# Separate buffers, rings and look-aheads for the row-major and transposed x, with per-step indices merged into one wider table on the sync queue

A Trainium2 kernel in raw Bass, reviewed for correctness before it was run.

## The reference

~~~python
import numpy as np
import jax
import jax.numpy as jnp
def _softmax(x, axis=-1):
    return jax.nn.softmax(x, axis=axis)
def _gelu(x):
    return jax.nn.gelu(x, approximate=True)
def _silu(x):
    return jax.nn.silu(x)
def _sigmoid(x):
    return jax.nn.sigmoid(x)
def _layernorm(x, axis=-1, eps=1e-05):
    m = jnp.mean(x, axis=axis, keepdims=True)
    v = jnp.var(x, axis=axis, keepdims=True)
    return (x - m) / jnp.sqrt(v + eps)
def _scatter_add(tgt, idx, src, axis=0):
    return tgt.at[idx].add(src)
def _segment_sum(src, seg, n):
    return jax.ops.segment_sum(src, seg, n)
kernel_name = 'mk_adaln_ffn_d1_seqx_r2_3c370b'
def setup_inputs(seed: int=0):
    np.random.seed(seed)
    _w = jnp.asarray
    def _rec_inputs():
        import jax
        import jax.numpy as jnp
        _rk = jax.random.key(seed)
        x = -0.0003929 + 0.9999 * jax.random.normal(jax.random.fold_in(_rk, 1), (128, 128, 512), jnp.float32)
        _lenS = 128 - jax.random.randint(jax.random.fold_in(_rk, 7), (128,), 0, max(1, 128 // 4) + 1, jnp.int32)
        _lenS2 = 128 - jax.random.randint(jax.random.fold_in(_rk, 8), (128,), 0, max(1, 128 // 4) + 1, jnp.int32)
        itok_B_0_63 = jax.random.randint(jax.random.fold_in(_rk, 11), (128,), 0, 64, jnp.int32)
        return (x, itok_B_0_63)
    x, itok_B_0_63 = _rec_inputs()
    def _L0_cond_setup():
        import jax, jax.numpy as jnp
        import numpy as np
        NUM_CATEGORIES = 64
        INPUT_DIM = 512
        HIDDEN_DIM = 512
        B = 128
        S = 64
        key = jax.random.key(seed)
        kx, kc, kw = jax.random.split(key, 3)
        x = jax.random.normal(kx, (B, S, INPUT_DIM), dtype=jnp.float32)
        cat_ids = jax.random.randint(kc, (B,), 0, NUM_CATEGORIES, dtype=jnp.int32)
        W = 0.02 * jax.random.normal(kw, (NUM_CATEGORIES, INPUT_DIM, HIDDEN_DIM), dtype=jnp.float32)
        b = jnp.zeros((NUM_CATEGORIES, HIDDEN_DIM), dtype=jnp.float32)
        return {'x': x, 'cat_ids': cat_ids, 'W': W, 'b': b}
    _L0_cond_all = _L0_cond_setup()
    _L0_cond_in = {k: v for k, v in _L0_cond_all.items() if k in ('W', 'b')}
    del _L0_cond_all
    def _L0_ffn_setup():
        import jax, jax.numpy as jnp
        import numpy as np
        EPS = 1e-08
        key = jax.random.key(seed)
        kx, kw = jax.random.split(key)
        x = jax.random.normal(kx, (8, 2048, 512), dtype=jnp.float32)
        weight = jax.random.normal(kw, (512, 512), dtype=jnp.float32) * (1.0 / np.sqrt(512))
        return {'x': x, 'weight': weight}
    _L0_ffn_all = _L0_ffn_setup()
    _L0_ffn_in = {k: v for k, v in _L0_ffn_all.items() if k in ('weight',)}
    del _L0_ffn_all
    return {'x': x, 'itok_B_0_63': itok_B_0_63, 'L0_cond_W': _L0_cond_in['W'], 'L0_cond_b': _L0_cond_in['b'], 'L0_ffn_weight': _L0_ffn_in['weight']}
def reference(x, itok_B_0_63, L0_cond_W, L0_cond_b, L0_ffn_weight):
    import jax
    import jax.numpy as jnp
    def _L0_cond_ref(x, cat_ids, W, b):
        import jax, jax.numpy as jnp
        import numpy as np
        NUM_CATEGORIES = 64
        INPUT_DIM = 512
        HIDDEN_DIM = 512
        B = 128
        S = 64
        selected_W = W[cat_ids]
        selected_b = b[cat_ids]
        out = jnp.einsum('bsd,bdh->bsh', x, selected_W) + selected_b[:, None, :]
        return out
    def _L0_ffn_ref(x, weight):
        import jax, jax.numpy as jnp
        import numpy as np
        EPS = 1e-08
        w_scale = jnp.mean(jnp.abs(weight)) + EPS
        u = weight / w_scale
        w_quant = u + jax.lax.stop_gradient(jnp.clip(jnp.round(u), -1.0, 1.0) - u)
        a_scale = jnp.max(jnp.abs(x), axis=-1, keepdims=True) + EPS
        z = jnp.clip(x / a_scale * 127.0, -128.0, 127.0)
        a_quant = z + jax.lax.stop_gradient(jnp.round(z) - z)
        y = jnp.einsum('bsi,oi->bso', a_quant, w_quant)
        y = y * (w_scale * a_scale / 127.0)
        return y
    x = x + _L0_ffn_ref(_L0_cond_ref(x, itok_B_0_63, L0_cond_W, L0_cond_b), L0_ffn_weight)
    return x
_drawn_inputs = setup_inputs
def setup_inputs(seed=0):
    import zlib
    import numpy as np
    out = dict(_drawn_inputs(seed))
    spreads = {'L0_cond_b': (0.0, 0.1)}
    factors = {}
    for name, (base, spread) in spreads.items():
        noise = np.random.default_rng([zlib.crc32(name.encode()), seed]).standard_normal(out[name].shape)
        drawn = base * np.exp(spread * noise) if base else spread * noise
        out[name] = jnp.asarray(drawn.astype(out[name].dtype))
    for name, factor in factors.items():
        out[name] = (out[name] * factor).astype(out[name].dtype)
    return out
~~~

## The kernel before

This version passed the check below.

~~~python
import concourse.bass as bass
from concourse import mybir
from contextlib import ExitStack
F32 = mybir.dt.float32
F32R = mybir.dt.float32r
BF16 = mybir.dt.bfloat16
I32 = mybir.dt.int32
I16 = mybir.dt.int16
ALU = mybir.AluOpType
ACT = mybir.ActivationFunctionType
AX = mybir.AxisListType
P = 128
EPS = 1e-8
LEVELS = 127.0
HALF_OFFSET = 2.0**14
ROUNDER = 1.5 * 2.0**23 + HALF_OFFSET
NEW, W_OFFSET, BIAS_OFFSET, CATEGORY, COLUMNS = 0, 1, 2, 3, 4
def adaln_ffn(nc, xx, itok, cond_w, cond_b, ffn_t, out):
    B, S, D = out.shape
    C, _, W_FREE = cond_w.shape
    H = cond_b.shape[1]
    O = ffn_t.shape[1] // (H // P)
    KD, KH = D // P, H // P
    assert B == P and S == P and O == D and W_FREE == KD * H
    U = 8
    W_RING, BIAS_RING, XT_RING, Q_RING, STAT_RING = 4, 8, 4, 4, 4
    COND_BANKS, PS_RING = 4, 2
    LO_AHEAD, HI_AHEAD, W_AHEAD, XX_AHEAD = 3, 4, 6, 4
    X_AHEAD, SEED_AHEAD, Y_BEHIND, STORE_BEHIND = 2, 2, 2, 3
    PIECES = 2
    PIECE = W_FREE // PIECES
    BUSY = 12
    ctx = ExitStack()
    with ctx:
        def sb(name, shape, dt=F32):
            return ctx.enter_context(nc.sbuf_tensor("sb_" + name, shape, dt))
        def sem(name):
            return ctx.enter_context(nc.semaphore(name))
        w_raw = sb("w_raw", [P, W_RING * W_FREE])
        w_hi = sb("w_hi", [P, W_RING * W_FREE], F32R)
        w_lo = sb("w_lo", [P, W_RING * W_FREE], F32R)
        bias = sb("bias", [P, BIAS_RING * H])
        x_both = sb("x_both", [P, U, 2 * D])
        xT_hi = sb("xT_hi", [P, XT_RING, D], F32R)
        xT_lo = sb("xT_lo", [P, XT_RING, D], F32R)
        a_rounded = sb("a_rounded", [P, Q_RING, H])
        aT = sb("aT", [P, Q_RING, H], BF16)
        absmax = sb("absmax", [P, STAT_RING])
        a_step = sb("a_step", [P, STAT_RING])
        a_inv = sb("a_inv", [P, STAT_RING])
        y_scale = sb("y_scale", [P, STAT_RING])
        ident = sb("ident", [P, P])
        ident_bf = sb("ident_bf", [P, P], BF16)
        ones = sb("ones", [P, P])
        zeros = sb("zeros", [P, H], BF16)
        rounder = sb("rounder", [P, 1])
        free_index = sb("free_index", [P, P])
        part_index = sb("part_index", [P, 1])
        cat_row_i = sb("cat_row_i", [P, B], I32)
        cat_col_i = sb("cat_col_i", [P, 1], I32)
        cat_row = sb("cat_row", [P, B])
        cat_col = sb("cat_col", [P, 1])
        key_row = sb("key_row", [P, B])
        key_col = sb("key_col", [P, 1])
        key_below = sb("key_below", [P, B])
        cat_below = sb("cat_below", [P, B])
        first_ids = sb("first_ids", [1, 3], I32)
        n_below = sb("n_below", [P, 1])
        rank = sb("rank", [P, 1])
        is_first = sb("is_first", [P, 1], BF16)
        later_cat = sb("later_cat", [P, B], BF16)
        place = sb("place", [P, B], BF16)
        cat_col_bf = sb("cat_col_bf", [P, 1], BF16)
        part_index_bf = sb("part_index_bf", [P, 1], BF16)
        n_cats_below = sb("n_cats_below", [P, 1], I32)
        slots = sb("slots", [P, 2], I32)
        w_offset_col = sb("w_offset_col", [P, 1], BF16)
        bias_offset_col = sb("bias_offset_col", [P, 1], BF16)
        table = sb("table", [1, B, COLUMNS], I32)
        element_table = sb("element_table", [1, B], I32)
        ffn_raw = sb("ffn_raw", [P, KH * O])
        ffn_abs = sb("ffn_abs", [P, KH * O], BF16)
        ffn_sum = sb("ffn_sum", [P, 1])
        w_scale = sb("w_scale", [P, 1])
        w_step = sb("w_step", [P, 1])
        half_up = sb("half_up", [P, 1])
        half_down = sb("half_down", [P, 1])
        ffn_minus = sb("ffn_minus", [P, KH * O], BF16)
        ffnT = sb("ffnT", [P, KH, O], BF16)
        marks = sb("marks", [P, 1])
        def ps(name, dt=F32, n=512):
            return ctx.enter_context(nc.psum_tensor("ps_" + name, [P, n], dt))
        cond_ps = [ps(f"cond{n}") for n in range(COND_BANKS)]
        y_ps = [ps(f"y{n}") for n in range(PS_RING)]
        aT_ps = [ps(f"aT{n}", BF16, 1024) for n in range(PS_RING)]
        cat_row_loaded = sem("cat_row_loaded")
        cat_col_loaded = sem("cat_col_loaded")
        ffn_loaded = sem("ffn_loaded")
        xT0_loaded = sem("xT0_loaded")
        w0_loaded = [sem(f"w0_loaded{k}") for k in range(KD)]
        bias0_loaded = sem("bias0_loaded")
        x_loaded = [sem(f"x_loaded{n}") for n in range(U)]
        w_loaded = [sem(f"w_loaded{n}") for n in range(U)]
        stored = [sem(f"stored{n}") for n in range(U)]
        consts_done = sem("consts_done")
        start_dve = sem("start_dve")
        first_there = sem("first_there")
        placed = sem("placed")
        offsets_there = sem("offsets_there")
        ffn_summed = sem("ffn_summed")
        ffn_sum_mm_done = sem("ffn_sum_mm_done")
        ffn_scaled = sem("ffn_scaled")
        ffn_minus_done = sem("ffn_minus_done")
        ffn_ternary = sem("ffn_ternary")
        table_done = sem("table_done")
        elements_done = sem("elements_done")
        counts_mm_done = sem("counts_mm_done")
        elements_mm_done = sem("elements_mm_done")
        table_mm_done = sem("table_mm_done")
        banks_opened = sem("banks_opened")
        w0_hi_done = sem("w0_hi_done")
        w0_lo_done = sem("w0_lo_done")
        x_taken = sem("x_taken")
        absmax_taken = sem("absmax_taken")
        x_hi_done = sem("x_hi_done")
        x_lo_done = sem("x_lo_done")
        w_hi_done = sem("w_hi_done")
        w_lo_done = sem("w_lo_done")
        bias_seeded = sem("bias_seeded")
        cond_mm_done = sem("cond_mm_done")
        absmax_done = sem("absmax_done")
        a_step_done = sem("a_step_done")
        a_inv_done = sem("a_inv_done")
        y_scale_done = sem("y_scale_done")
        a_rounded_done = sem("a_rounded_done")
        aT_done = sem("aT_done")
        aT_moved = sem("aT_moved")
        y_mm_done = sem("y_mm_done")
        y_done = sem("y_done")
        block = ctx.enter_context(nc.Block())
        def row_of(eng, step, first, n):
            _, values = nc.values_load_multi_w_load_instructions(
                table[0:1, bass.ds(step, 1), first:first + n].rearrange("a s c -> a (s c)"),
                engines=[eng.engine], skip_runtime_bounds_check_because=
                "the table's entries are clamped or ranks among 128 when it is computed")
            return values
        def bounded(eng, value, most):
            return nc.s_assert_within(value, 0, most, skip_runtime_bounds_check_because=
                                      "the table's entries are clamped categories, ranks and slots")
        def element_of(eng, step):
            _, (element,) = nc.values_load_multi_w_load_instructions(
                element_table[0:1, bass.ds(step, 1)], engines=[eng.engine],
                skip_runtime_bounds_check_because="the elements of the table are ranks among 128")
            return bounded(eng, element, B - 1)
        def w_slot(eng, step):
            new, offset = row_of(eng, step, NEW, 2)
            return bounded(eng, new, 1), bounded(eng, offset, (W_RING - 1) * W_FREE)
        def over_steps(eng, body):
            for u in range(U):
                body(0, u, True, False)
            with eng.Fori(1, B // U - 1) as group:
                r0 = eng.snap(group * U)
                for u in range(U):
                    body(r0, u, False, False)
            for u in range(U):
                body(B - U, u, False, True)
        def x_landed(step, n):
            return (step - n) * (16 // U) + 16
        def w_landed(step, n):
            return (step - n) * (32 // U) + (0 if n == 0 else 32)
        @block.sync
        def _(sp):
            sp.dma_start(cat_row_i[:, :], itok.rearrange("(a b) -> a b", a=1).to_broadcast([P, B])).then_inc(cat_row_loaded, 16)
            sp.dma_start(cat_col_i[:, :], itok.rearrange("(p a) -> p a", a=1)).then_inc(cat_col_loaded, 16)
            sp.dma_start(ffn_raw[:, :], ffn_t[:, :]).then_inc(ffn_loaded, 16)
            def store(step, n):
                element = element_of(sp, step)
                sp.wait_ge(y_done, step + 1)
                sp.dma_start(out[bass.ds(element, 1), :, :].rearrange("a s o -> (a s) o"),
                             x_both[:, n, 0:O]).then_inc(stored[n], 16)
            def load_x(element, n):
                sp.dma_start(x_both[:, n, :],
                             xx[bass.ds(element, 1), :, :].rearrange("a s d -> (a s) d")).then_inc(x_loaded[n], 16)
            def load_w(step, n, freed):
                new, w_offset, bias_offset, category = row_of(sp, step, NEW, 4)
                new = bounded(sp, new, 1)
                w_offset = bounded(sp, w_offset, (W_RING - 1) * W_FREE)
                bias_offset = bounded(sp, bias_offset, (BIAS_RING - 1) * H)
                category = bounded(sp, category, C - 1)
                with sp.If(new > 0):
                    if freed is not None:
                        sp.wait_ge(w_lo_done, freed)
                    sp.dma_start(w_raw[:, bass.ds(w_offset, W_FREE)],
                                 cond_w[bass.ds(category, 1), :, :].rearrange("c p f -> (c p) f"),
                                 ).then_inc(w_loaded[n], 16)
                    sp.dma_start(bias[:, bass.ds(bias_offset, H)],
                                 cond_b[bass.ds(category, 1), :].to_broadcast([P, H])).then_inc(w_loaded[n], 16)
                with sp.Else():
                    sp.sem_inc(w_loaded[n], 32)
            sp.wait_ge(first_there, 1)
            _, (category, _, element) = nc.values_load_multi_w_load_instructions(
                first_ids[0:1, 0:3], engines=[sp.engine], skip_runtime_bounds_check_because=
                "a clamped category, and an element among 128")
            element = bounded(sp, element, B - 1)
            category = bounded(sp, category, C - 1)
            sp.dma_start(x_both[:, 0, D:2 * D],
                         xx[bass.ds(element, 1), :, D:2 * D].rearrange("a s d -> (a s) d")).then_inc(xT0_loaded, 16)
            for k in range(KD):
                sp.dma_start(w_raw[:, k * H:(k + 1) * H],
                             cond_w[bass.ds(category, 1), :, k * H:(k + 1) * H].rearrange("c p f -> (c p) f"),
                             ).then_inc(w0_loaded[k], 16)
                if k == 0:
                    sp.dma_start(bias[:, 0:H], cond_b[bass.ds(category, 1), :].to_broadcast([P, H])
                                 ).then_inc(bias0_loaded, 16)
            sp.dma_start(x_both[:, 0, 0:D],
                         xx[bass.ds(element, 1), :, 0:D].rearrange("a s d -> (a s) d")).then_inc(x_loaded[0], 16)
            sp.wait_ge(elements_done, 1)
            load_x(element_of(sp, 1), 1)
            sp.wait_ge(table_done, 1)
            for step in range(1, W_RING):
                load_w(step, step, None)
                if step + 1 < XX_AHEAD:
                    load_x(element_of(sp, step + 1), step + 1)
            for step in range(W_RING, W_AHEAD):
                if step == W_RING:
                    sp.wait_ge(w0_lo_done, KD)
                load_w(step, step, None if step == W_RING else PIECES * (step - W_RING))
            def body(r0, u, first, last):
                r = r0 + u
                if not first or u >= STORE_BEHIND:
                    store(r - STORE_BEHIND, (u - STORE_BEHIND) % U)
                if not last or u + XX_AHEAD < U:
                    n = (u + XX_AHEAD) % U
                    element = element_of(sp, r + XX_AHEAD)
                    if not first or u + XX_AHEAD >= U:
                        sp.wait_ge(stored[n], (r + XX_AHEAD - U - n) * (16 // U) + 16)
                    load_x(element, n)
                if not last or u + W_AHEAD < U:
                    load_w(r + W_AHEAD, (u + W_AHEAD) % U, (r + W_AHEAD - W_RING) * PIECES)
            over_steps(sp, body)
            for u in range(U - STORE_BEHIND, U):
                store(B - U + u, u)
            for n in range(U):
                sp.wait_ge(stored[n], 16 * (B // U))
        @block.gpsimd
        def _(pool):
            pool.memset(ident[:, :], 1.0).then_inc(consts_done, 1)
            pool.memset(ones[:, :], 1.0).then_inc(consts_done, 1)
            pool.memset(rounder[:, :], ROUNDER).then_inc(consts_done, 1)
            pool.iota(free_index[:, :], [[1, P]], base=0, channel_multiplier=0,
                      allow_small_or_imprecise_dtypes=True).then_inc(consts_done, 1)
            pool.iota(part_index[:, :], [[1, 1]], base=0, channel_multiplier=1,
                      allow_small_or_imprecise_dtypes=True).then_inc(consts_done, 1)
            pool.memset(zeros[:, :], 0.0).then_inc(consts_done, 1)
            pool.wait_ge(consts_done, 6)
            pool.affine_select(out=ident[:, :], in_=ident[:, :], compare_op=ALU.is_equal, fill=0.0,
                               base=0, pattern=[[-1, P]], channel_multiplier=1).then_inc(consts_done, 1)
            def split_x(step, n):
                if n == 0 and type(step) is int and step == 0:
                    pool.wait_ge(xT0_loaded, 16)
                else:
                    pool.wait_ge(x_loaded[n], x_landed(step, n))
                    pool.sem_inc(x_taken, 1)
                m = n % XT_RING
                pool.tensor_copy(xT_hi[:, m, :], x_both[:, n, D:2 * D]).then_inc(x_hi_done, 1)
                pool.wait_ge(x_hi_done, step + 1)
                pool.tensor_tensor(xT_lo[:, m, :], x_both[:, n, D:2 * D], xT_hi[:, m, :].bitcast(F32),
                                   ALU.subtract).then_inc(x_lo_done, 1)
            for step in range(X_AHEAD):
                split_x(step, step)
            def body(r0, u, first, last):
                r = r0 + u
                if not last or u + X_AHEAD < U:
                    if not first or u + X_AHEAD >= XT_RING:
                        pool.wait_ge(cond_mm_done, r + X_AHEAD - XT_RING + 1)
                    split_x(r + X_AHEAD, (u + X_AHEAD) % U)
                s = u % STAT_RING
                if first and u == 0:
                    pool.wait_ge(ffn_scaled, 1)
                pool.wait_ge(absmax_done, r + 1)
                pool.sem_inc(absmax_taken, 1)
                pool.tensor_scalar(y_scale[:, s:s + 1], absmax[:, s:s + 1], EPS, w_step[:, 0:1],
                                   ALU.add, ALU.mult).then_inc(y_scale_done, 1)
            over_steps(pool, body)
        @block.scalar
        def _(act):
            def bias_slot(step):
                (bias_offset,) = row_of(act, step, BIAS_OFFSET, 1)
                return bounded(act, bias_offset, (BIAS_RING - 1) * H)
            def seed(bias_offset, n):
                act.activation(cond_ps[n % COND_BANKS][:, :], bias[:, bass.ds(bias_offset, H)],
                               ACT.Copy).then_inc(bias_seeded, 1)
            def split_high(new, offset, step, n):
                with act.If(new > 0):
                    act.wait_ge(w_loaded[n], w_landed(step, n))
                    for piece in range(PIECES):
                        at = offset + piece * PIECE
                        act.activation(w_hi[:, bass.ds(at, PIECE)], w_raw[:, bass.ds(at, PIECE)],
                                       ACT.Copy).then_inc(w_hi_done, 1)
                with act.Else():
                    if type(step) is not int or step > 1:
                        act.wait_ge(w_hi_done, (step - 1) * PIECES)
                    act.sem_inc(w_hi_done, PIECES)
            act.wait_ge(consts_done, 3)
            act.activation(marks[:, 0:1], rounder[:, :], ACT.Abs)
            act.wait_ge(elements_mm_done, 1)
            act.activation(element_table[:, :], y_ps[1][0:1, 0:B], ACT.Copy).then_inc(elements_done, 1)
            act.wait_ge(ffn_loaded, 16)
            act.activation(ffn_abs[:, :], ffn_raw[:, :], ACT.Abs,
                           accum_out=ffn_sum[:, 0:1]).then_inc(ffn_summed, 1)
            for k in range(KD):
                act.wait_ge(w0_loaded[k], 16)
                act.activation(w_hi[:, k * H:(k + 1) * H], w_raw[:, k * H:(k + 1) * H],
                               ACT.Copy).then_inc(w0_hi_done, 1)
                if k == 0:
                    act.wait_ge(banks_opened, COND_BANKS)
                    act.wait_ge(bias0_loaded, 16)
                    seed(0, 0)
            act.wait_ge(table_done, 1)
            for step in range(1, HI_AHEAD):
                new, offset = w_slot(act, step)
                if step < SEED_AHEAD:
                    bias_offset = bias_slot(step)
                split_high(new, offset, step, step)
                if step < SEED_AHEAD:
                    act.wait_ge(w_loaded[step], 32)
                    seed(bias_offset, step)
            def move(step, n, first):
                act.wait_ge(aT_done, step + 1)
                if not first or n >= Q_RING:
                    act.wait_ge(y_mm_done, step - Q_RING + 1)
                act.activation(aT[:, n % Q_RING, :], aT_ps[n % PS_RING][:, 0:H].bitcast(I16), ACT.Copy,
                               bias=-HALF_OFFSET).then_inc(aT_moved, 1)
            def body(r0, u, first, last):
                r = r0 + u
                if not first or u:
                    move(r - 1, (u - 1) % U, first)
                if not first or u >= Q_RING:
                    act.wait_ge(aT_done, r - Q_RING + 1)
                act.wait_ge(a_inv_done, r + 1)
                act.activation(a_rounded[:, u % Q_RING, :], cond_ps[u % COND_BANKS][:, :], ACT.Identity,
                               bias=rounder[:, 0:1], scale=a_inv[:, u % STAT_RING:u % STAT_RING + 1]).then_inc(a_rounded_done, 1)
                if last and u == U - 1:
                    move(r, u, False)
                if not last or u + SEED_AHEAD < U:
                    bias_offset = bias_slot(r + SEED_AHEAD)
                    n = (u + SEED_AHEAD) % U
                    act.wait_ge(w_loaded[n], w_landed(r + SEED_AHEAD, n))
                    seed(bias_offset, n)
                if not last or u + HI_AHEAD < U:
                    new, offset = w_slot(act, r + HI_AHEAD)
                    split_high(new, offset, r + HI_AHEAD, (u + HI_AHEAD) % U)
            over_steps(act, body)
        @block.vector
        def _(dve):
            begun = [0]
            def begin(instruction):
                begun[0] += 1
                instruction.then_inc(start_dve, 1)
            def done():
                dve.wait_ge(start_dve, begun[0])
            dve.wait_ge(cat_row_loaded, 16)
            begin(dve.tensor_scalar(cat_row[:, :], cat_row_i[:, :], 0.0, float(C - 1), ALU.max, ALU.min))
            dve.wait_ge(consts_done, 7)
            done()
            begin(dve.scalar_tensor_tensor(key_row[:, :], cat_row[:, :], float(B), free_index[:, :], ALU.mult, ALU.add))
            begin(dve.tensor_reduce(first_ids[0:1, 0:1], cat_row[0:1, :], AX.X, ALU.min))
            done()
            begin(dve.tensor_reduce(first_ids[0:1, 1:2], key_row[0:1, :], AX.X, ALU.min))
            done()
            dve.tensor_scalar(first_ids[0:1, 2:3], first_ids[0:1, 1:2], B - 1, None, ALU.bitwise_and).then_inc(first_there, 1)
            dve.wait_ge(cat_col_loaded, 16)
            begin(dve.tensor_scalar(cat_col[:, :], cat_col_i[:, :], 0.0, float(C - 1), ALU.max, ALU.min))
            done()
            begin(dve.scalar_tensor_tensor(key_col[:, :], cat_col[:, :], float(B), part_index[:, :], ALU.mult, ALU.add))
            begin(dve.tensor_scalar(cat_below[:, :], cat_row[:, :], cat_col[:, 0:1], None, ALU.is_lt))
            begin(dve.tensor_scalar(later_cat[:, :], cat_row[:, :], cat_col[:, 0:1], None, ALU.is_gt))
            done()
            begin(dve.tensor_copy(cat_col_bf[:, :], cat_col[:, :]))
            begin(dve.tensor_copy(part_index_bf[:, :], part_index[:, :]))
            begin(dve.tensor_scalar(key_below[:, :], key_row[:, :], key_col[:, 0:1], None, ALU.is_lt))
            begin(dve.tensor_reduce(n_below[:, :], cat_below[:, :], AX.X, ALU.add))
            done()
            begin(dve.tensor_reduce(rank[:, :], key_below[:, :], AX.X, ALU.add))
            done()
            begin(dve.tensor_tensor(is_first[:, :], rank[:, :], n_below[:, :], ALU.is_equal))
            begin(dve.tensor_scalar(place[:, :], free_index[:, :], rank[:, 0:1], None, ALU.is_equal))
            done()
            dve.sem_inc(placed, 1)
            dve.wait_ge(counts_mm_done, 1)
            begin(dve.tensor_copy(n_cats_below[:, :], y_ps[0][:, 0:1]))
            done()
            begin(dve.tensor_scalar(slots[:, 0:1], n_cats_below[:, :], W_RING - 1, None, ALU.bitwise_and))
            begin(dve.tensor_scalar(slots[:, 1:2], n_cats_below[:, :], BIAS_RING - 1, None, ALU.bitwise_and))
            done()
            begin(dve.tensor_scalar(w_offset_col[:, :], slots[:, 0:1], float(W_FREE), None, ALU.mult))
            begin(dve.tensor_scalar(bias_offset_col[:, :], slots[:, 1:2], float(H), None, ALU.mult))
            begin(dve.tensor_copy(ident_bf[:, :], ident[:, :]))
            done()
            dve.sem_inc(offsets_there, 1)
            dve.wait_ge(table_mm_done, 1)
            dve.tensor_copy(table[:, :, :].rearrange("a b c -> a (b c)"), cond_ps[COND_BANKS - 1][0:1, :]).then_inc(table_done, 1)
            for k in range(KD):
                dve.wait_ge(w0_hi_done, k + 1)
                dve.tensor_tensor(w_lo[:, k * H:(k + 1) * H], w_raw[:, k * H:(k + 1) * H],
                                  w_hi[:, k * H:(k + 1) * H].bitcast(F32), ALU.subtract).then_inc(w0_lo_done, 1)
            def split_low(new, offset, step):
                with dve.If(new > 0):
                    for piece in range(PIECES):
                        at = offset + piece * PIECE
                        dve.wait_ge(w_hi_done, (step - 1) * PIECES + piece + 1)
                        dve.tensor_tensor(w_lo[:, bass.ds(at, PIECE)], w_raw[:, bass.ds(at, PIECE)],
                                          w_hi[:, bass.ds(at, PIECE)].bitcast(F32), ALU.subtract).then_inc(w_lo_done, 1)
                with dve.Else():
                    if type(step) is not int or step > 1:
                        dve.wait_ge(w_lo_done, (step - 1) * PIECES)
                    dve.sem_inc(w_lo_done, PIECES)
            dve.wait_ge(table_done, 1)
            for step in range(1, LO_AHEAD):
                new, offset = w_slot(dve, step)
                split_low(new, offset, step)
            def ternary_begin():
                dve.wait_ge(ffn_sum_mm_done, 1)
                begin(dve.tensor_scalar(w_scale[:, :], y_ps[0][:, 8:9], 1.0 / (O * H), EPS, ALU.mult, ALU.add))
                done()
                begin(dve.tensor_scalar(half_up[:, :], w_scale[:, :], 0.5, None, ALU.mult))
                begin(dve.tensor_scalar(half_down[:, :], w_scale[:, :], -0.5, None, ALU.mult))
                dve.tensor_scalar(w_step[:, :], w_scale[:, :], 1.0 / LEVELS, None, ALU.mult).then_inc(ffn_scaled, 1)
                done()
                dve.tensor_scalar(ffn_minus[:, :], ffn_raw[:, :], half_down[:, 0:1], None,
                                  ALU.is_lt).then_inc(ffn_minus_done, 1)
            def ternary_end():
                dve.wait_ge(ffn_minus_done, 1)
                dve.scalar_tensor_tensor(ffnT[:, :, :].rearrange("p k o -> p (k o)"), ffn_raw[:, :], half_up[:, 0:1],
                                         ffn_minus[:, :], ALU.is_gt, ALU.subtract).then_inc(ffn_ternary, 1)
            def result(step, n):
                s = n % STAT_RING
                dve.wait_ge(y_mm_done, step + 1)
                dve.wait_ge(y_scale_done, step + 1)
                dve.scalar_tensor_tensor(x_both[:, n, 0:O], y_ps[n % PS_RING][:, :], y_scale[:, s:s + 1],
                                         x_both[:, n, 0:D], ALU.mult, ALU.add).then_inc(y_done, 1)
            def body(r0, u, first, last):
                r = r0 + u
                s = u % STAT_RING
                dve.wait_ge(cond_mm_done, r + 1)
                dve.tensor_reduce(absmax[:, s:s + 1], cond_ps[u % COND_BANKS][:, :], AX.X, ALU.max,
                                  apply_absolute_value=True).then_inc(absmax_done, 1)
                dve.wait_ge(absmax_done, r + 1)
                dve.tensor_scalar(a_step[:, s:s + 1], absmax[:, s:s + 1], EPS, 1.0 / LEVELS,
                                  ALU.add, ALU.mult).then_inc(a_step_done, 1)
                dve.wait_ge(a_step_done, r + 1)
                dve.reciprocal(a_inv[:, s:s + 1], a_step[:, s:s + 1]).then_inc(a_inv_done, 1)
                if first and u == 0:
                    ternary_begin()
                elif first and u == 1:
                    ternary_end()
                else:
                    if first and u == Y_BEHIND:
                        dve.wait_ge(x_loaded[0], 16)
                    result(r - Y_BEHIND, (u - Y_BEHIND) % U)
                if not last or u + LO_AHEAD < U:
                    new, offset = w_slot(dve, r + LO_AHEAD)
                    split_low(new, offset, r + LO_AHEAD)
            over_steps(dve, body)
            for u in range(U - Y_BEHIND, U):
                result(B - U + u, u)
        @block.tensor
        def _(pe):
            def open_bank(n):
                pe.matmul(cond_ps[n][:, :], zeros[:, 0:P], zeros[:, :], start=True, stop=True,
                          skip_group_check=True).then_inc(banks_opened, 1)
            pe.wait_ge(consts_done, 6)
            for n in range(COND_BANKS - 1):
                open_bank(n)
            pe.wait_ge(placed, 1)
            pe.matmul(y_ps[0][:, 0:1], later_cat[:, :], is_first[:, :], start=True, stop=True).then_inc(counts_mm_done, 1)
            pe.matmul(y_ps[1][0:1, 0:B], part_index_bf[:, 0:1], place[:, :], start=True, stop=True).then_inc(elements_mm_done, 1)
            table_ps = cond_ps[COND_BANKS - 1][0:1, :].rearrange("a (b c) -> a b c", c=COLUMNS)
            pe.matmul(table_ps[:, :, NEW], is_first[:, 0:1], place[:, :], start=True, stop=False, skip_group_check=True)
            pe.matmul(table_ps[:, :, CATEGORY], cat_col_bf[:, 0:1], place[:, :], start=False, stop=False, skip_group_check=True)
            pe.wait_ge(offsets_there, 1)
            pe.matmul(table_ps[:, :, W_OFFSET], w_offset_col[:, 0:1], place[:, :], start=False, stop=False, skip_group_check=True)
            pe.matmul(table_ps[:, :, BIAS_OFFSET], bias_offset_col[:, 0:1], place[:, :], start=False, stop=True,
                      skip_group_check=True).then_inc(table_mm_done, 1)
            def keep_busy(n):
                for _ in range(n):
                    pe.matmul(y_ps[1][:, :], zeros[:, 0:P], zeros[:, :], start=True, stop=True)
            pe.wait_ge(elements_done, 1)
            keep_busy(BUSY // 2)
            pe.wait_ge(table_done, 1)
            open_bank(COND_BANKS - 1)
            pe.wait_ge(ffn_summed, 1)
            pe.matmul(y_ps[0][:, 8:9], ones[:, :], ffn_sum[:, :], start=True, stop=True).then_inc(ffn_sum_mm_done, 1)
            keep_busy(BUSY - BUSY // 2)
            def second_product(step, n, first):
                pe.wait_ge(aT_moved, step + 1)
                if first and n == 0:
                    pe.wait_ge(ffn_ternary, 1)
                if not first or n >= PS_RING:
                    pe.wait_ge(y_done, step - PS_RING + 1)
                for k in range(KH):
                    last_mm = pe.matmul(y_ps[n % PS_RING][:, :], aT[:, n % Q_RING, k * P:(k + 1) * P],
                                        ffnT[:, k, :], start=(k == 0), stop=(k == KH - 1))
                last_mm.then_inc(y_mm_done, 1)
            def a_transpose(step, n, first):
                pe.wait_ge(a_rounded_done, step + 1)
                if not first or n >= PS_RING:
                    pe.wait_ge(aT_moved, step - PS_RING + 1)
                low = a_rounded[:, n % Q_RING, :].bitcast(BF16).rearrange("p (h two) -> p h two", two=2)
                for k in range(KH):
                    last_t = pe.transpose(aT_ps[n % PS_RING][:, k * P:(k + 1) * P],
                                          low[:, k * P:(k + 1) * P, 0], ident_bf[:, :])
                last_t.then_inc(aT_done, 1)
            def body(r0, u, first, last):
                r = r0 + u
                _, offset = w_slot(pe, r)
                start = first and u == 0
                pe.wait_ge(x_lo_done, r + 1)
                pe.wait_ge(bias_seeded, r + 1)
                n = u % XT_RING
                for k in range(KD):
                    if start:
                        pe.wait_ge(w0_lo_done, k + 1)
                    elif k * PIECES % KD == 0:
                        pe.wait_ge(w_lo_done, (r - 1) * PIECES + k * PIECES // KD + 1)
                    x_hi_k = xT_hi[:, n, k * P:(k + 1) * P]
                    x_lo_k = xT_lo[:, n, k * P:(k + 1) * P]
                    w_hi_k = w_hi[:, bass.ds(offset + k * H, H)]
                    w_lo_k = w_lo[:, bass.ds(offset + k * H, H)]
                    ps_cond = cond_ps[u % COND_BANKS][:, :]
                    pe.matmul(ps_cond, x_hi_k, w_hi_k, start=False, stop=False, skip_group_check=True)
                    pe.matmul(ps_cond, x_hi_k, w_lo_k, start=False, stop=False, skip_group_check=True)
                    last_mm = pe.matmul(ps_cond, x_lo_k, w_hi_k, start=False, stop=(k == KD - 1), skip_group_check=True)
                last_mm.then_inc(cond_mm_done, 1)
                if not first or u >= 1:
                    a_transpose(r - 1, (u - 1) % U, first)
                if not first or u >= Y_BEHIND:
                    second_product(r - Y_BEHIND, (u - Y_BEHIND) % U, first)
                if last and u == U - 1:
                    second_product(r - 1, u - 1, False)
                    a_transpose(r, u, False)
                    second_product(r, u, False)
            over_steps(pe, body)
def kernel(x, itok_B_0_63, L0_cond_W, L0_cond_b, L0_ffn_weight):
    import numpy as np
    import concourse.bacc as bacc
    from concourse.bass_utils import run_bass_kernel_spmd
    nc = bacc.Bacc("TRN2", target_bir_lowering=False, num_devices=1)
    x, w, ffn = np.asarray(x), np.asarray(L0_cond_W), np.asarray(L0_ffn_weight)
    B, S, D = x.shape
    C, _, H = w.shape
    O = ffn.shape[0]
    x_t = x.reshape(B, S, D // P, P).transpose(0, 3, 2, 1).reshape(B, P, D // P * S)
    w_rows = w.reshape(C, D // P, P, H).transpose(0, 2, 1, 3).reshape(C, P, D // P * H)
    ffn_rows = ffn.T.reshape(H // P, P, O).transpose(1, 0, 2).reshape(P, H // P * O)
    arrays, args = {}, []
    given = {"xx": np.concatenate([x, x_t], axis=2), "itok": itok_B_0_63, "cond_w": w_rows, "cond_b": L0_cond_b, "ffn_t": ffn_rows}
    for name, a in given.items():
        a = np.ascontiguousarray(a)
        arrays[name] = a
        args.append(nc.dram_tensor(name, a.shape, mybir.dt.from_np(a.dtype), kind="ExternalInput").ap())
    out = nc.dram_tensor("out", x.shape, mybir.dt.float32, kind="ExternalOutput").ap()
    adaln_ffn(nc, *args, out)
    return run_bass_kernel_spmd(nc, [arrays], core_ids=[0]).results[0]["out"]
~~~

## The change

The combined x buffer is split into `x_rows`, an eight-slot ring loaded one step ahead, and `xT_raw`, a four-slot ring loaded five steps ahead, so that each is fetched when it is needed and SBUF use falls. The element indices move into the category table as three extra columns. Each column is shifted by its own look-ahead, so the sync engine reads everything one trip needs from a single row, `r + W_AHEAD`. GpSimd waits on the transposed load alone, and VectorE waits on the row load just before the residual add.

~~~diff
--- before.py
+++ after.py
@@ -13,20 +13,21 @@
 EPS = 1e-8
 LEVELS = 127.0
 HALF_OFFSET = 2.0**14
 ROUNDER = 1.5 * 2.0**23 + HALF_OFFSET
-NEW, W_OFFSET, BIAS_OFFSET, CATEGORY, COLUMNS = 0, 1, 2, 3, 4
-def adaln_ffn(nc, xx, itok, cond_w, cond_b, ffn_t, out):
-    B, S, D = out.shape
+NEW, W_OFFSET, BIAS_OFFSET, CATEGORY, XT_ELEMENT, ROWS_ELEMENT, OUT_ELEMENT, COLUMNS = 0, 1, 2, 3, 4, 5, 6, 8
+CAT_COLUMNS = 4
+def adaln_ffn(nc, x, x_t, itok, cond_w, cond_b, ffn_t, out):
+    B, S, D = x.shape
     C, _, W_FREE = cond_w.shape
     H = cond_b.shape[1]
     O = ffn_t.shape[1] // (H // P)
     KD, KH = D // P, H // P
     assert B == P and S == P and O == D and W_FREE == KD * H
     U = 8
     W_RING, BIAS_RING, XT_RING, Q_RING, STAT_RING = 4, 8, 4, 4, 4
     COND_BANKS, PS_RING = 4, 2
-    LO_AHEAD, HI_AHEAD, W_AHEAD, XX_AHEAD = 3, 4, 6, 4
+    LO_AHEAD, HI_AHEAD, W_AHEAD, XT_AHEAD, ROWS_AHEAD = 3, 4, 6, 5, 1
     X_AHEAD, SEED_AHEAD, Y_BEHIND, STORE_BEHIND = 2, 2, 2, 3
     PIECES = 2
     PIECE = W_FREE // PIECES
     BUSY = 12
@@ -39,9 +40,10 @@
         w_raw = sb("w_raw", [P, W_RING * W_FREE])
         w_hi = sb("w_hi", [P, W_RING * W_FREE], F32R)
         w_lo = sb("w_lo", [P, W_RING * W_FREE], F32R)
         bias = sb("bias", [P, BIAS_RING * H])
-        x_both = sb("x_both", [P, U, 2 * D])
+        x_rows = sb("x_rows", [P, U, D])
+        xT_raw = sb("xT_raw", [P, XT_RING, D])
         xT_hi = sb("xT_hi", [P, XT_RING, D], F32R)
         xT_lo = sb("xT_lo", [P, XT_RING, D], F32R)
         a_rounded = sb("a_rounded", [P, Q_RING, H])
         aT = sb("aT", [P, Q_RING, H], BF16)
@@ -75,10 +77,9 @@
         n_cats_below = sb("n_cats_below", [P, 1], I32)
         slots = sb("slots", [P, 2], I32)
         w_offset_col = sb("w_offset_col", [P, 1], BF16)
         bias_offset_col = sb("bias_offset_col", [P, 1], BF16)
-        table = sb("table", [1, B, COLUMNS], I32)
-        element_table = sb("element_table", [1, B], I32)
+        table = sb("table", [1, B + W_AHEAD + STORE_BEHIND, COLUMNS], I32)
         ffn_raw = sb("ffn_raw", [P, KH * O])
         ffn_abs = sb("ffn_abs", [P, KH * O], BF16)
         ffn_sum = sb("ffn_sum", [P, 1])
         w_scale = sb("w_scale", [P, 1])
@@ -95,12 +96,12 @@
         aT_ps = [ps(f"aT{n}", BF16, 1024) for n in range(PS_RING)]
         cat_row_loaded = sem("cat_row_loaded")
         cat_col_loaded = sem("cat_col_loaded")
         ffn_loaded = sem("ffn_loaded")
-        xT0_loaded = sem("xT0_loaded")
         w0_loaded = [sem(f"w0_loaded{k}") for k in range(KD)]
         bias0_loaded = sem("bias0_loaded")
-        x_loaded = [sem(f"x_loaded{n}") for n in range(U)]
+        xT_loaded = [sem(f"xT_loaded{n}") for n in range(XT_RING)]
+        rows_loaded = [sem(f"rows_loaded{n}") for n in range(U)]
         w_loaded = [sem(f"w_loaded{n}") for n in range(U)]
         stored = [sem(f"stored{n}") for n in range(U)]
         consts_done = sem("consts_done")
         start_dve = sem("start_dve")
@@ -146,13 +147,8 @@
             return values
         def bounded(eng, value, most):
             return nc.s_assert_within(value, 0, most, skip_runtime_bounds_check_because=
                                       "the table's entries are clamped categories, ranks and slots")
-        def element_of(eng, step):
-            _, (element,) = nc.values_load_multi_w_load_instructions(
-                element_table[0:1, bass.ds(step, 1)], engines=[eng.engine],
-                skip_runtime_bounds_check_because="the elements of the table are ranks among 128")
-            return bounded(eng, element, B - 1)
         def w_slot(eng, step):
             new, offset = row_of(eng, step, NEW, 2)
             return bounded(eng, new, 1), bounded(eng, offset, (W_RING - 1) * W_FREE)
         def over_steps(eng, body):
@@ -163,27 +159,30 @@
                 for u in range(U):
                     body(r0, u, False, False)
             for u in range(U):
                 body(B - U, u, False, True)
-        def x_landed(step, n):
+        def xT_landed(step, n):
+            return (step - n) * (16 // XT_RING) + 16
+        def rows_landed(step, n):
             return (step - n) * (16 // U) + 16
         def w_landed(step, n):
             return (step - n) * (32 // U) + (0 if n == 0 else 32)
         @block.sync
         def _(sp):
             sp.dma_start(cat_row_i[:, :], itok.rearrange("(a b) -> a b", a=1).to_broadcast([P, B])).then_inc(cat_row_loaded, 16)
             sp.dma_start(cat_col_i[:, :], itok.rearrange("(p a) -> p a", a=1)).then_inc(cat_col_loaded, 16)
             sp.dma_start(ffn_raw[:, :], ffn_t[:, :]).then_inc(ffn_loaded, 16)
-            def store(step, n):
-                element = element_of(sp, step)
+            def store(element, step, n):
                 sp.wait_ge(y_done, step + 1)
                 sp.dma_start(out[bass.ds(element, 1), :, :].rearrange("a s o -> (a s) o"),
-                             x_both[:, n, 0:O]).then_inc(stored[n], 16)
-            def load_x(element, n):
-                sp.dma_start(x_both[:, n, :],
-                             xx[bass.ds(element, 1), :, :].rearrange("a s d -> (a s) d")).then_inc(x_loaded[n], 16)
-            def load_w(step, n, freed):
-                new, w_offset, bias_offset, category = row_of(sp, step, NEW, 4)
+                             x_rows[:, n, :]).then_inc(stored[n], 16)
+            def load_xT(element, n):
+                sp.dma_start(xT_raw[:, n, :],
+                             x_t[bass.ds(element, 1), :, :].rearrange("a p f -> (a p) f")).then_inc(xT_loaded[n], 16)
+            def load_rows(element, n):
+                sp.dma_start(x_rows[:, n, :],
+                             x[bass.ds(element, 1), :, :].rearrange("a s d -> (a s) d")).then_inc(rows_loaded[n], 16)
+            def load_w(new, w_offset, bias_offset, category, n, freed):
                 new = bounded(sp, new, 1)
                 w_offset = bounded(sp, w_offset, (W_RING - 1) * W_FREE)
                 bias_offset = bounded(sp, bias_offset, (BIAS_RING - 1) * H)
                 category = bounded(sp, category, C - 1)
@@ -202,45 +201,52 @@
                 first_ids[0:1, 0:3], engines=[sp.engine], skip_runtime_bounds_check_because=
                 "a clamped category, and an element among 128")
             element = bounded(sp, element, B - 1)
             category = bounded(sp, category, C - 1)
-            sp.dma_start(x_both[:, 0, D:2 * D],
-                         xx[bass.ds(element, 1), :, D:2 * D].rearrange("a s d -> (a s) d")).then_inc(xT0_loaded, 16)
+            load_xT(element, 0)
             for k in range(KD):
                 sp.dma_start(w_raw[:, k * H:(k + 1) * H],
                              cond_w[bass.ds(category, 1), :, k * H:(k + 1) * H].rearrange("c p f -> (c p) f"),
                              ).then_inc(w0_loaded[k], 16)
                 if k == 0:
                     sp.dma_start(bias[:, 0:H], cond_b[bass.ds(category, 1), :].to_broadcast([P, H])
                                  ).then_inc(bias0_loaded, 16)
-            sp.dma_start(x_both[:, 0, 0:D],
-                         xx[bass.ds(element, 1), :, 0:D].rearrange("a s d -> (a s) d")).then_inc(x_loaded[0], 16)
-            sp.wait_ge(elements_done, 1)
-            load_x(element_of(sp, 1), 1)
+            load_rows(element, 0)
+            sp.wait_ge(elements_done, 3)
             sp.wait_ge(table_done, 1)
-            for step in range(1, W_RING):
-                load_w(step, step, None)
-                if step + 1 < XX_AHEAD:
-                    load_x(element_of(sp, step + 1), step + 1)
+            def xT_of(row):
+                (element,) = row_of(sp, row, XT_ELEMENT, 1)
+                return bounded(sp, element, B - 1)
+            for step in range(1, XT_AHEAD):
+                element = xT_of(step + W_AHEAD - XT_AHEAD)
+                if step >= XT_RING:
+                    sp.wait_ge(x_lo_done, step - XT_RING + 1)
+                load_xT(element, step % XT_RING)
+                if step < W_RING:
+                    load_w(*row_of(sp, step, NEW, 4), step, None)
             for step in range(W_RING, W_AHEAD):
                 if step == W_RING:
                     sp.wait_ge(w0_lo_done, KD)
-                load_w(step, step, None if step == W_RING else PIECES * (step - W_RING))
+                load_w(*row_of(sp, step, NEW, 4), step, None if step == W_RING else PIECES * (step - W_RING))
             def body(r0, u, first, last):
                 r = r0 + u
+                row = row_of(sp, r + W_AHEAD, NEW, OUT_ELEMENT + 1)
                 if not first or u >= STORE_BEHIND:
-                    store(r - STORE_BEHIND, (u - STORE_BEHIND) % U)
-                if not last or u + XX_AHEAD < U:
-                    n = (u + XX_AHEAD) % U
-                    element = element_of(sp, r + XX_AHEAD)
-                    if not first or u + XX_AHEAD >= U:
-                        sp.wait_ge(stored[n], (r + XX_AHEAD - U - n) * (16 // U) + 16)
-                    load_x(element, n)
+                    store(bounded(sp, row[OUT_ELEMENT], B - 1), r - STORE_BEHIND, (u - STORE_BEHIND) % U)
+                if not last or u + XT_AHEAD < U:
+                    sp.wait_ge(x_lo_done, r + XT_AHEAD - XT_RING + 1)
+                    load_xT(bounded(sp, row[XT_ELEMENT], B - 1), (u + XT_AHEAD) % XT_RING)
+                if not last or u + ROWS_AHEAD < U:
+                    n = (u + ROWS_AHEAD) % U
+                    if not first or u + ROWS_AHEAD >= U:
+                        sp.wait_ge(stored[n], rows_landed(r + ROWS_AHEAD - U, n))
+                    load_rows(bounded(sp, row[ROWS_ELEMENT], B - 1), n)
                 if not last or u + W_AHEAD < U:
-                    load_w(r + W_AHEAD, (u + W_AHEAD) % U, (r + W_AHEAD - W_RING) * PIECES)
+                    load_w(*row[0:4], (u + W_AHEAD) % U, (r + W_AHEAD - W_RING) * PIECES)
             over_steps(sp, body)
             for u in range(U - STORE_BEHIND, U):
-                store(B - U + u, u)
+                (element,) = row_of(sp, B - U + u + STORE_BEHIND + W_AHEAD, OUT_ELEMENT, 1)
+                store(bounded(sp, element, B - 1), B - U + u, u)
             for n in range(U):
                 sp.wait_ge(stored[n], 16 * (B // U))
         @block.gpsimd
         def _(pool):
@@ -255,17 +261,14 @@
             pool.wait_ge(consts_done, 6)
             pool.affine_select(out=ident[:, :], in_=ident[:, :], compare_op=ALU.is_equal, fill=0.0,
                                base=0, pattern=[[-1, P]], channel_multiplier=1).then_inc(consts_done, 1)
             def split_x(step, n):
-                if n == 0 and type(step) is int and step == 0:
-                    pool.wait_ge(xT0_loaded, 16)
-                else:
-                    pool.wait_ge(x_loaded[n], x_landed(step, n))
-                    pool.sem_inc(x_taken, 1)
                 m = n % XT_RING
-                pool.tensor_copy(xT_hi[:, m, :], x_both[:, n, D:2 * D]).then_inc(x_hi_done, 1)
+                pool.wait_ge(xT_loaded[m], xT_landed(step, m))
+                pool.sem_inc(x_taken, 1)
+                pool.tensor_copy(xT_hi[:, m, :], xT_raw[:, m, :]).then_inc(x_hi_done, 1)
                 pool.wait_ge(x_hi_done, step + 1)
-                pool.tensor_tensor(xT_lo[:, m, :], x_both[:, n, D:2 * D], xT_hi[:, m, :].bitcast(F32),
+                pool.tensor_tensor(xT_lo[:, m, :], xT_raw[:, m, :], xT_hi[:, m, :].bitcast(F32),
                                    ALU.subtract).then_inc(x_lo_done, 1)
             for step in range(X_AHEAD):
                 split_x(step, step)
             def body(r0, u, first, last):
@@ -303,9 +306,12 @@
                     act.sem_inc(w_hi_done, PIECES)
             act.wait_ge(consts_done, 3)
             act.activation(marks[:, 0:1], rounder[:, :], ACT.Abs)
             act.wait_ge(elements_mm_done, 1)
-            act.activation(element_table[:, :], y_ps[1][0:1, 0:B], ACT.Copy).then_inc(elements_done, 1)
+            for column, behind in ((XT_ELEMENT, W_AHEAD - XT_AHEAD), (ROWS_ELEMENT, W_AHEAD - ROWS_AHEAD),
+                                   (OUT_ELEMENT, W_AHEAD + STORE_BEHIND)):
+                act.activation(table[:, behind:behind + B, column], y_ps[1][0:1, 0:B],
+                               ACT.Copy).then_inc(elements_done, 1)
             act.wait_ge(ffn_loaded, 16)
             act.activation(ffn_abs[:, :], ffn_raw[:, :], ACT.Abs,
                            accum_out=ffn_sum[:, 0:1]).then_inc(ffn_summed, 1)
             for k in range(KD):
@@ -398,9 +404,10 @@
             begin(dve.tensor_copy(ident_bf[:, :], ident[:, :]))
             done()
             dve.sem_inc(offsets_there, 1)
             dve.wait_ge(table_mm_done, 1)
-            dve.tensor_copy(table[:, :, :].rearrange("a b c -> a (b c)"), cond_ps[COND_BANKS - 1][0:1, :]).then_inc(table_done, 1)
+            dve.tensor_copy(table[:, 0:B, 0:CAT_COLUMNS],
+                            cond_ps[COND_BANKS - 1][0:1, :].rearrange("a (b c) -> a b c", c=CAT_COLUMNS)).then_inc(table_done, 1)
             for k in range(KD):
                 dve.wait_ge(w0_hi_done, k + 1)
                 dve.tensor_tensor(w_lo[:, k * H:(k + 1) * H], w_raw[:, k * H:(k + 1) * H],
                                   w_hi[:, k * H:(k + 1) * H].bitcast(F32), ALU.subtract).then_inc(w0_lo_done, 1)
@@ -436,10 +443,11 @@
             def result(step, n):
                 s = n % STAT_RING
                 dve.wait_ge(y_mm_done, step + 1)
                 dve.wait_ge(y_scale_done, step + 1)
-                dve.scalar_tensor_tensor(x_both[:, n, 0:O], y_ps[n % PS_RING][:, :], y_scale[:, s:s + 1],
-                                         x_both[:, n, 0:D], ALU.mult, ALU.add).then_inc(y_done, 1)
+                dve.wait_ge(rows_loaded[n], rows_landed(step, n))
+                dve.scalar_tensor_tensor(x_rows[:, n, :], y_ps[n % PS_RING][:, :], y_scale[:, s:s + 1],
+                                         x_rows[:, n, :], ALU.mult, ALU.add).then_inc(y_done, 1)
             def body(r0, u, first, last):
                 r = r0 + u
                 s = u % STAT_RING
                 dve.wait_ge(cond_mm_done, r + 1)
@@ -454,10 +462,8 @@
                     ternary_begin()
                 elif first and u == 1:
                     ternary_end()
                 else:
-                    if first and u == Y_BEHIND:
-                        dve.wait_ge(x_loaded[0], 16)
                     result(r - Y_BEHIND, (u - Y_BEHIND) % U)
                 if not last or u + LO_AHEAD < U:
                     new, offset = w_slot(dve, r + LO_AHEAD)
                     split_low(new, offset, r + LO_AHEAD)
@@ -474,9 +480,9 @@
                 open_bank(n)
             pe.wait_ge(placed, 1)
             pe.matmul(y_ps[0][:, 0:1], later_cat[:, :], is_first[:, :], start=True, stop=True).then_inc(counts_mm_done, 1)
             pe.matmul(y_ps[1][0:1, 0:B], part_index_bf[:, 0:1], place[:, :], start=True, stop=True).then_inc(elements_mm_done, 1)
-            table_ps = cond_ps[COND_BANKS - 1][0:1, :].rearrange("a (b c) -> a b c", c=COLUMNS)
+            table_ps = cond_ps[COND_BANKS - 1][0:1, :].rearrange("a (b c) -> a b c", c=CAT_COLUMNS)
             pe.matmul(table_ps[:, :, NEW], is_first[:, 0:1], place[:, :], start=True, stop=False, skip_group_check=True)
             pe.matmul(table_ps[:, :, CATEGORY], cat_col_bf[:, 0:1], place[:, :], start=False, stop=False, skip_group_check=True)
             pe.wait_ge(offsets_there, 1)
             pe.matmul(table_ps[:, :, W_OFFSET], w_offset_col[:, 0:1], place[:, :], start=False, stop=False, skip_group_check=True)
@@ -484,9 +490,9 @@
                       skip_group_check=True).then_inc(table_mm_done, 1)
             def keep_busy(n):
                 for _ in range(n):
                     pe.matmul(y_ps[1][:, :], zeros[:, 0:P], zeros[:, :], start=True, stop=True)
-            pe.wait_ge(elements_done, 1)
+            pe.wait_ge(elements_done, 3)
             keep_busy(BUSY // 2)
             pe.wait_ge(table_done, 1)
             open_bank(COND_BANKS - 1)
             pe.wait_ge(ffn_summed, 1)
@@ -553,9 +559,9 @@
     x_t = x.reshape(B, S, D // P, P).transpose(0, 3, 2, 1).reshape(B, P, D // P * S)
     w_rows = w.reshape(C, D // P, P, H).transpose(0, 2, 1, 3).reshape(C, P, D // P * H)
     ffn_rows = ffn.T.reshape(H // P, P, O).transpose(1, 0, 2).reshape(P, H // P * O)
     arrays, args = {}, []
-    given = {"xx": np.concatenate([x, x_t], axis=2), "itok": itok_B_0_63, "cond_w": w_rows, "cond_b": L0_cond_b, "ffn_t": ffn_rows}
+    given = {"x": x, "x_t": x_t, "itok": itok_B_0_63, "cond_w": w_rows, "cond_b": L0_cond_b, "ffn_t": ffn_rows}
     for name, a in given.items():
         a = np.ascontiguousarray(a)
         arrays[name] = a
         args.append(nc.dram_tensor(name, a.shape, mybir.dt.from_np(a.dtype), kind="ExternalInput").ap())
~~~

## The check

The check is the build for the chip, then a run in the instruction-level simulator with its race detector on. The run must end, and the outputs must be finite and agree with the reference within bounds. The ways it can end:

A. it passes
B. a data race: two accesses to the same memory (SBUF, PSUM or DRAM) that nothing orders, a PSUM bank conflict among them
C. a semaphore race: a wait that different increments can meet, or an increment or clear that is not ordered with a wait and can change what the wait sees
D. deadlock or hang: instructions wait on each other for ever, whether the build finds the cycle, the simulator stops, or the run times out
E. NaN or inf turns up in an output or on the way
F. wrong values: finite, but they differ from the reference by more than the check allows
G. a read of memory that was never written or still holds another tile's data, or an access out of bounds
H. the build refuses the kernel: no space, an operand or instruction that the hardware rules do not allow, or a check of the builder such as low-precision accumulation
I. the chip stops the program with an error

## The review, before the run

**Table offsets.** ScalarE writes XT at row step+1 (6−5), ROWS at step+5 (6−1) and OUT at step+9 (6+3). The trip reads row r+6, which gives XT step r+5, ROWS step r+1 and OUT step r−3. These match `XT_AHEAD`, `ROWS_AHEAD` and `STORE_BEHIND`. The prologue `xT_of(step + W_AHEAD - XT_AHEAD)` reads row step+1, which is right. The tail stores read rows 134 to 136 of 137, in bounds and written (OUT covers 9 to 136).

**Unwritten cells (least trust).** `row_of(sp, r + W_AHEAD, NEW, OUT_ELEMENT + 1)` always loads seven entries, and nothing clears the table.
- For r = 0..2, OUT at rows 6 to 8 was never written.
- For r = 122..127, the category columns at rows 128 to 133 were never written. XT is unwritten from row 129, and ROWS at row 133.
- Every use is guarded: `u >= STORE_BEHIND`, `u + XT_AHEAD < U`, `u + ROWS_AHEAD < U`, `u + W_AHEAD < U`. The last XT used is at row 128, the last ROWS at row 132.
- The junk stays in unused int32 registers and reaches no `bounded`, address or branch. It fails only if the register load itself objects to unwritten bytes.

**Table writers.** ScalarE writes columns 4 to 6 and VectorE writes `table[:, 0:B, 0:CAT_COLUMNS]`, with nothing ordering the two. Their bytes are disjoint but interleaved, so only a detector that compares bounding ranges would complain. SP reads after `elements_done` ≥ 3 and `table_done` ≥ 1. ScalarE, VectorE and PE read only category columns, after `table_done`.

**`y_ps[1]`.** ScalarE now reads it three times. PE's `keep_busy` rewrites that bank only after `pe.wait_ge(elements_done, 3)`. Safe.

**`xT_raw` ring of 4.** The load of step s waits for `x_lo_done` ≥ s−3, so the split of step s−4 has finished. That split waited for `x_hi_done` first, so both reads are over. `xT_landed` is (s−n)·4+16, which is 16 per lap of 4. The next DMA on each semaphore is ordered behind the previous wait through `x_lo_done`.

**`x_rows` ring of 8.** The load of step r+1 waits on `stored[n]` for step r−7, whose store was issued in trip r−4. `rows_landed` gives 16 per lap of 8: step 0 needs 16 and step 127 needs 256. `result` waits on `rows_loaded[n]` before reading. The next load on that semaphore follows `y_done` and then `stored`, so increments of two laps cannot mix.

**Deadlock.** SP trip r needs:
- `y_done` ≥ r−2, whose rows were loaded by trip r−4;
- `x_lo_done` ≥ r+2, whose transposed tile was also loaded by trip r−4;
- `w_lo_done` ≥ 2(r+2), whose weights were loaded by trip r−4.

None depends on an SP trip at or after r. In the prologue, step 4 needs `x_lo_done` ≥ 1, which uses only the step 0 load. GpSimd's split of step 2 needs no absmax, and later splits trail by enough trips.

**Removed waits.** The older `stored` wait on step r−4 is gone. `w_loaded` and bias reuse still rest on `store(r-3)` waiting for `y_done`, which follows the ScalarE seed reads.

**Shapes, space, arguments.** 128·`CAT_COLUMNS` = 512 matches the PSUM row on both sides of the copy. Copy from fp32 PSUM to int32 was already used, and only the stride is new. SBUF shrinks: 32 KiB of `x_both` becomes 24 KiB, and the table, less the dropped `element_table`, grows by under 2 KiB. The `given` order matches the new signature. Seven values per register load instead of four is the only new builder demand.

**Numerics.** The arithmetic is unchanged; only the buffers holding x differ.

Chances: A 0.74, B 0.07, C 0.02, D 0.02, E 0.02, F 0.02, G 0.07, H 0.03, I 0.01.
Forecast: A.

## The result

The version read memory that it had not written, or went out of bounds.

~~~text
RuntimeError: Attempt to read data for sbuf tensor sb_table (id: 47) accessed memory that's partially uninitialized
~~~

## The repair

A later version passed the same check. Against the failing version:

~~~diff
--- before.py
+++ after.py
@@ -258,7 +258,8 @@
             pool.iota(part_index[:, :], [[1, 1]], base=0, channel_multiplier=1,
                       allow_small_or_imprecise_dtypes=True).then_inc(consts_done, 1)
             pool.memset(zeros[:, :], 0.0).then_inc(consts_done, 1)
-            pool.wait_ge(consts_done, 6)
+            pool.memset(table[:, :, :], 0).then_inc(consts_done, 1)
+            pool.wait_ge(consts_done, 7)
             pool.affine_select(out=ident[:, :], in_=ident[:, :], compare_op=ALU.is_equal, fill=0.0,
                                base=0, pattern=[[-1, P]], channel_multiplier=1).then_inc(consts_done, 1)
             def split_x(step, n):
@@ -367,7 +368,7 @@
                 dve.wait_ge(start_dve, begun[0])
             dve.wait_ge(cat_row_loaded, 16)
             begin(dve.tensor_scalar(cat_row[:, :], cat_row_i[:, :], 0.0, float(C - 1), ALU.max, ALU.min))
-            dve.wait_ge(consts_done, 7)
+            dve.wait_ge(consts_done, 8)
             done()
             begin(dve.scalar_tensor_tensor(key_row[:, :], cat_row[:, :], float(B), free_index[:, :], ALU.mult, ALU.add))
             begin(dve.tensor_reduce(first_ids[0:1, 0:1], cat_row[0:1, :], AX.X, ALU.min))
~~~

## Which parts matter

Each of these was run through the same check:

- only the part of the repair at lines 261 to 261 (from `pool.wait_ge(consts_done, 6)`) of the failing version: failed with a data race ("RaceCondition: Single-core race (core 0) / READ(sb_ident) without proper synchronization with prior op WRITE(sb_ident) which is Pool instruction #13, but this READ is only synchronized with Pool instructions through #12. / Prior Instruction I-1612 :  PL TensorScalarAffineSelect wait:S[consts_done]>=7 out=[dt.float32@sb_ident_set:[[128, 128], [1, 128]]] in=[R[Pool_zero], dt.float32@sb_ident_set:[[128, 128], [1, 128]]] base=0 pattern=[[-1, 128]] channel_multiplier=1 compare_op=AluOpType.is_equal fill_value=nan  update:S[consts_done]++1")
- only the part of the repair at lines 370 to 370 (from `dve.wait_ge(consts_done, 7)`) of the failing version: deadlocked ("DeadlockException: Deadlock detected! / simulate(): machine quiescent with 46 timeline(s) still parked — deadlock: /   core 0 I-1613: parked on SemWait { wait: SyncWait { sync_type: semaphore, id: 108, ant_name: Some("xT_loaded0"), wait_mode: sem_ge_imm, wait_value: Some(16), wait_reg: None }, receive_overhead_ns: 8 }")

## Why

**The fault.** The sync engine's loop body opens with `row = row_of(sp, r + W_AHEAD, NEW, OUT_ELEMENT + 1)`. It stands ahead of every guard, so each trip reads columns 0 to 6 of row r+6, whether or not that trip needs them all.

The table has 137 rows, and in the failing version nothing fills it as a whole. Its writers are these:

- VectorE writes columns 0 to 3 of rows 0 to 127, with `table[:, 0:B, 0:CAT_COLUMNS]`.
- ScalarE writes three shifted columns with `table[:, behind:behind + B, column]`: XT in rows 1 to 128, ROWS in rows 5 to 132, OUT in rows 9 to 136.

At r = 0 the read covers row 6, whose OUT cell has no writer. Rows 7 and 8 (r = 1 and 2) lack OUT as well. At the end, r = 122 to 127 read rows 128 to 133, which have no category columns. XT is also missing from row 129 on, and ROWS in row 133. The other cells of these rows that the read covers are written, which fits "partially uninitialized" on `sb_table`.

All reads of the table before r = 0 on the sync queue touch written cells. The prologue takes XT from rows 2 to 5 and category columns from rows 1 to 5. The other engines read category columns of steps 0 to 127 only. By the code, then, the first offending read is row 6 at r = 0. The message names neither row nor instruction.

The older kernel did not have this. Its `load_w` and `element_of` read `table` and `element_table` inside the body's guards, for steps that exist. The change moved the read in front of the guards.

**The repair.** `pool.memset(table[:, :, :], 0).then_inc(consts_done, 1)` removes the fault, because every cell then has a writer. The zeros in the cells that had none are never used. `store`, `load_xT`, `load_rows` and `load_w` take entries of `row` only under guards that keep to written cells. So the repair makes the read defined and changes no value the kernel uses.

The two changed waits do not touch the fault. They keep the counts on `consts_done` right once an increment is added. Before, GpSimd's memsets and iotas made six increments and its `affine_select` made the seventh. With the memset, the seventh is the memset and the eighth is the `affine_select`.

- The hunk at line 261 alone (memset and GpSimd's wait of 7) raced on `sb_ident`. VectorE still waited for 7, which no longer covers the `affine_select`, Pool instruction #13. VectorE's reader of `ident` is `dve.tensor_copy(ident_bf[:, :], ident[:, :])`. In its code that copy comes before the increment of `offsets_there`, which leads to `table_done`; the loop's table reads come after `table_done`. That run therefore says nothing about the table.
- The hunk at line 370 alone deadlocked. Only seven increments exist, all of them on GpSimd ahead of its `split_x`. VectorE waits for an eighth that the code does not contain. Later in VectorE's code is the increment of `first_there`, for which the sync engine waits before `load_xT(element, 0)`. GpSimd has made its seven increments and then parks in `split_x` on `xT_loaded0` at 16, as printed.

The new wait of 8 also puts the memset before both table writers. VectorE writes the table later in its own queue. ScalarE writes it after `elements_mm_done`, which PE raises after VectorE's `placed`.

**Not settled.** GpSimd's wait of 7 was not tried apart from the memset. Clearing only the cells without a writer, or loading only the columns a peeled trip needs, would also do by the code; not run.

## On a chip

No wrong output on a chip follows from the code: the cells without a writer would load whatever bytes are there into registers, and no guarded branch of the body uses them for an address, a wait or a branch. Nothing shown describes how the chip treats a register load of unwritten SBUF bytes.

## The review in hindsight

The review found the cause and chose another letter. Under "Unwritten cells (least trust)" it listed exactly the cells at fault: OUT at rows 6 to 8, the category columns at rows 128 to 133, XT from row 129, ROWS at row 133. It then closed the suspicion with "Every use is guarded" and "The junk stays in unused int32 registers", and gave G 0.07.

The step that went wrong is the swap of read for use. The check fails a register load of SBUF bytes that were never written, whatever becomes of the value. The review wrote "It fails only if the register load itself objects to unwritten bytes" and held that unlikely, with no line to support it.

The code showed the answer. `row = row_of(sp, r + W_AHEAD, NEW, OUT_ELEMENT + 1)` precedes the first `if` of the body, and no line clears `table`. A suspicion with row numbers and no line that closes it should have carried the forecast.

The rest held. The repaired version passed with ScalarE's and VectorE's interleaved column writes still unordered, and with the rings, the look-aheads and every wait but the two on `consts_done` unchanged.

## What to carry to other kernels

When several guarded table reads are merged into one wide read, compare the rows and columns of the new read with what has been written on the first and last trips, where shifted columns leave gaps. Count the load itself as the read: the simulator here refused a load of partly unwritten bytes whose unwritten entries no code used. When a memset is added to close such gaps and it increments a shared semaphore, recount every wait on that semaphore. Here one half of the repair alone gave a race and the other half alone gave a deadlock.
